# A change to a kernel

A Trainium2 kernel in raw Bass. Each change is traced through the code before it is run; then its result is given, and at the end why.

## The inputs

From the reference program:

~~~python
kernel_name = 'mk_rec_standalone_d1_rec_r8_b161b8'
~~~

The reference program's inputs, by name, type and shape:

~~~text
r_goby_idx: int32 [2048]
r_is_indel: int32 [2048]
r_matches_ref: int32 [2048]
r_from_seq: int32 [2048, 64]
r_to_seq: int32 [2048, 64]
r_count_fwd: int32 [2048]
r_count_rev: int32 [2048]
r_nwf_numbers: int32 [11, 2048, 32]
r_nwf_freqs: int32 [11, 2048, 32]
L0_rec_goby_emb: float32 [100, 4]
L0_rec_bool_emb: float32 [2, 2]
L0_rec_count_emb: float32 [12500, 5]
L0_rec_base_emb: float32 [85, 6]
L0_rec_seq_Wx: float32 [6, 256]
L0_rec_seq_Wh: float32 [64, 256]
L0_rec_seq_b: float32 [256]
L0_rec_nwf_num_emb: float32 [6, 1000, 4]
L0_rec_nwf_freq_emb: float32 [6, 1000, 4]
L0_rec_nwf_Wx: float32 [6, 8, 32]
L0_rec_nwf_Wh: float32 [6, 8, 32]
L0_rec_nwf_b: float32 [6, 32]
L0_rec_reduce_W: float32 [234, 64]
L0_rec_reduce_b: float32 [64]
~~~

## The kernel

This version passes the check below. Parts that the changes do not touch are left out, as marked.

~~~python
from contextlib import ExitStack
import numpy as np
import concourse.bass as bass
from concourse import mybir
F32 = mybir.dt.float32
BF16 = mybir.dt.bfloat16
I32 = mybir.dt.int32
I16 = mybir.dt.int16
ALU = mybir.AluOpType
ACT = mybir.ActivationFunctionType
P = 128
B = 2048
SLOTS = B // P
LANES = P
SEQ_T, NWF_T = 64, 32
SEQ_H, SEQ_E, VOCAB = 64, 6, 85
NWF_H, NWF_E, NWF_ROWS = 8, 8, 1000
FEATURES = 11
COLS = FEATURES * LANES
SETS = [(0, 2), (2, 2), (4, 2), (6, 2), (8, 1), (9, 2)]
NSETS = len(SETS)
OUT = 64
CH = 512
CELLS = []
for _r in range(NWF_T + 1):
    for _p in range(2):
        if _r < NWF_T:
            CELLS += [("seq", 2 * _r + _p, 0), ("seq", 2 * _r + _p, 1)]
        if _r:
            CELLS.append(("nwf", _r - 1, _p))
NCELLS = len(CELLS)
NUMBER = {x: n for n, x in enumerate(CELLS)}
NWF_AT = [(0, 512), (1024, 192)]
# ... lines 34 to 39 stand in the diff
        PAIRS += [[(_ty, _m, (0, 1)), (_ty, _m, (2, 3))] for _ty in range(2)]
    else:
        PAIRS.append([(_ty, _m, (0, 1, 2, 3)) for _ty in range(2)])
# ... lines 43 to 52 stand in the diff
    _first = NUMBER["seq", 2 * _r, 0]
# ... lines 54 to 61 stand in the diff
REST = FEATURES * NWF_H + SMALL_DIMS
X_ROWS = 9 * SEQ_E
C_ID, C_RED, C_DIAG, C_LOW, C_HIGH, C_SEQ, C_XP, C_BP, C_ALL = 0, 128, 192, 256, 257, 258, 259, 262, 265
def at_least(eng, sem, value):
    if value > 0:
        eng.wait_ge(sem, value)
def build(nc, goby_idx, is_indel, matches_ref, from_seq, to_seq, count_fwd, count_rev, numbers, freqs,
          goby_emb, bool_emb, count_emb, base_emb, seq_Wx, seq_Wh, seq_b, num_emb, freq_emb,
          nwf_Wx, nwf_Wh, nwf_b, reduce_W, reduce_b, consts, out):
    ctx = ExitStack()
    with ctx:
        def sb(name, shape, dt, stack=ctx):
            return stack.enter_context(nc.sbuf_tensor(name, shape, dt))
# ... lines 75 to 81 stand in the diff
        seq_wh = sb("seq_wh", [P, 4, SEQ_H], F32)
        seq_wx = sb("seq_wx", [P, 4, SEQ_H], BF16)
        seq_out_w = sb("seq_out_w", [P, OUT], F32)
        nwf_w = sb("nwf_w", [P, 2, NSETS, 4, 64], F32)
        nwf_bias = sb("nwf_bias", [P, NSETS * 4, 8, 8], BF16)
        ones = sb("ones", [P, CH], BF16)
        tab = sb("tab", [P, 3, 2 * NSETS, 32], BF16)
        seq_tab = sb("seq_tab", [P, 64], BF16)
# ... lines 90 to 92 left out
        nwf_rows = sb("nwf_rows", [P, NSETS * 4, 8], F32)
        bias_f = sb("bias_f", [P, NSETS * 32], F32)
        prep = ExitStack()
        nidx = FEATURES * SLOTS * NWF_T
        nwf_in = [sb(f"nwf_in{k}", [P, nidx], I32, prep) for k in range(2)]
        seq_in = [sb(f"seq_in{k}", [P, SLOTS * SEQ_T], I32, prep) for k in range(2)]
# ... lines 99 to 103 left out
        NT = 2 * NSETS + 1
# ... lines 105 to 107 left out
        XB = 4 * SEQ_H + NSETS * 32
# ... lines 109 to 115 left out
        tp = [prep.enter_context(nc.psum_tensor(f"tp{n}", [P, 4, LANES], BF16)) for n in range(4)]
# ... lines 117 to 125 left out
        s_few_idx = sem("s_few_idx")
        s_small_set = sem("s_small_set")
        s_digits = sem("s_digits")
        s_turned = sem("s_turned")
        s_evicted = sem("s_evicted")
        s_stored = [sem(f"s_stored{k}") for k in range(2)]
# ... lines 132 to 138 stand in the diff
        def turned_at(n, grp):
# ... lines 140 to 149 stand in the diff
            sp.wait_ge(s_evicted, groups_before[n + 1])
            if kind == "seq":
                for odd in range(2):
# ... lines 153 to 162 stand in the diff
            weight_dmas.append((seq_wh[base:base + 64, :, :].rearrange("p g u -> p (g u)"), seq_Wh))
            for n in range(9):
                weight_dmas.append((xb_f[base + SEQ_E * n:base + SEQ_E * (n + 1), 0:4 * SEQ_H], seq_Wx))
            weight_dmas.append((xb_f[base + X_ROWS:base + X_ROWS + 3, 0:4 * SEQ_H],
                                seq_b[None, :].to_broadcast([3, 4 * SEQ_H])))
            weight_dmas.append((xb_f[base:base + 3, 4 * SEQ_H:XB],
                                nwf_b.rearrange("m g -> (m g)")[None, :].to_broadcast([3, NSETS * 32])))
        for s in range(8):
            for base, w in ((0, nwf_Wh), (64, nwf_Wx)):
                row_dmas.append((nwf_rows[base + 8 * s:base + 8 * s + 8, :, :].rearrange(
                    "p (m g) u -> p m (g u)", m=NSETS), w.rearrange("m d c -> d m c")))
        for ty, src in enumerate((num_emb, freq_emb)):
            for m in range(NSETS):
                t = tab_f[:, 2 * m + ty, :].rearrange("p (a d) -> p a d", d=4)
                table_dmas.append((t[:, 0:7, :], src[m, 0:7 * P, :].rearrange("(a b) d -> b a d", b=P)))
                table_dmas.append((t[0:NWF_ROWS - 7 * P, 7, :], src[m, 7 * P:NWF_ROWS, :]))
        table_dmas.append((tab_f[0:VOCAB, 2 * NSETS, 0:SEQ_E], base_emb))
        for at, src in ((0, reduce_W[146:234, :]), (88, reduce_W[0:8, :]), (96, reduce_W[136:146, :]),
                        (106, reduce_b[None, :])):
            late_dmas.append((rest_w[at:at + src.shape[0], :], src))
        late_dmas.append((seq_out_w[:, :], reduce_W[8:136, :]))
        def gather_small(pool, places):
            for n, s in places:
                table = (goby_emb, bool_emb, bool_emb, count_emb, count_emb)[n]
                at, width = ((0, 4), (4, 2), (6, 2), (8, 5), (13, 5))[n]
                nc.gpsimd.indirect_dma_start(
                    out=small_rows[:, s, at:at + width], out_offset=None, in_=table,
# ... lines 190 to 193 left out
        with nc.Block() as block:
            @block.sync
            def _(sp):
                for n, src in enumerate((goby_idx, is_indel, matches_ref, count_fwd, count_rev)):
                    sp.dma_start(few_in[:, n, :], src.rearrange("(b s) -> b s", s=SLOTS)).then_inc(s_few, 16)
                for k, src in enumerate((from_seq, to_seq)):
                    sp.dma_start(seq_in[k][:, :], src.rearrange("(b s) t -> b (s t)", s=SLOTS)).then_inc(s_in[k], 16)
                sp.dma_start(cst[:, :], consts).then_inc(s_cst, 16)
                for k, src in enumerate((numbers, freqs)):
                    sp.dma_start(nwf_in[k][:, :].rearrange("p (j c) -> p j c", j=FEATURES),
# ... lines 204 to 217 left out
                for n in range(2):
                    sp.wait_ge(s_stored[n], 16 * stores_before(len(PASSES) + n))
                sp.wait_ge(s_rows, 16 * len(row_dmas))
            @block.scalar
            def _(act):
                for n, (k, kind) in enumerate(PASSES):
                    if n >= 2:
                        act.wait_ge(s_stored[n % 2], 16 * stores_before(n))
                    for grp in range(GROUPS[n]):
                        at = groups_before[n] + grp
                        act.wait_ge(s_turned, at + 1)
                        nc.scalar.copy(turned_at(n, grp), tp[at % 4][:, :, :]).then_inc(s_evicted, 1)
            @block.gpsimd
            def _(pool):
# ... lines 232 to 239 left out
            def _(dve):
# ... lines 241 to 246 left out
                nc.vector.memset(seq_tab[:, :], 0.0)
                nc.vector.memset(xb_f[:, :], 0.0).then_inc(s_zero, 1)
                def in_range(near, wrap, src, rows):
                    link(nc.vector.tensor_scalar(near, src, float(-rows), float(rows - 1), ALU.max, ALU.min))
                    link(nc.vector.tensor_scalar(wrap, near, 0.0, float(rows), ALU.is_lt, ALU.mult))
                    link(nc.vector.tensor_tensor(near, near, wrap, ALU.add))
                dve.wait_ge(s_few, 16 * 5)
                for n, rows in enumerate((100, 2, 2, 12500, 12500)):
                    in_range(few_f[:, n, :], few_idx[:, n, :], few_in[:, n, :], rows)
                nc.vector.tensor_copy(few_idx[:, :, :], few_f[:, :, :]).then_inc(s_few_idx, 1)
                dve.wait_ge(s_cst, 16)
                link(nc.vector.tensor_copy(ident_bf[:, :], cst[:, C_ID:C_ID + P]))
                for n, (k, kind) in enumerate(PASSES):
                    w = SLOTS * SEQ_T if k < 2 else nidx
                    if kind != "high":
# ... lines 262 to 266 left out
                    if kind == "seq":
                        last = nc.vector.tensor_copy(dig[n % 2][:, 0:w], near[:, 0:w])
                    else:
                        mask, bits = (127, LOW_BITS) if kind == "low" else (7 << 7, HIGH_BITS)
                        last = nc.vector.tensor_scalar(dig[n % 2][:, 0:w].bitcast(I16), near[:, 0:w], mask, bits,
                                                       ALU.bitwise_and, ALU.bitwise_or)
                    last.then_inc(s_digits, 1)
# ... lines 274 to 282 left out
                nc.vector.tensor_copy(tab[:, :, :, :], tab_p[:, :, 0:2 * NSETS, :])
                for j in range(3):
                    nc.vector.tensor_copy(
                        seq_tab[:, 3 * SEQ_E * j:3 * SEQ_E * (j + 1)].rearrange("p (i d) -> p i d", i=3),
                        tab_p[:, :, 2 * NSETS, 0:SEQ_E])
                nc.vector.memset(seq_tab[:, X_ROWS:X_ROWS + 3], 1.0)
                dve.wait_ge(s_weights, 16 * len(weight_dmas))
                in_parts(lambda part: xb_p[:, part, :], xb_f[:, :], xb_r[:, :])
                for at, n, mask in ((0, 4 * SEQ_H, C_XP), (4 * SEQ_H, NSETS * 32, C_BP)):
                    cols = slice(at, at + n)
                    link(nc.vector.tensor_scalar(xb_s[:, cols], xb_p[:, 0, cols], cst[:, mask:mask + 1], None, ALU.mult))
                    link(nc.vector.scalar_tensor_tensor(out=xb_t[:, cols], in0=xb_p[:, 1, cols],
                                                        scalar=cst[:, mask + 1:mask + 2], in1=xb_s[:, cols],
                                                        op0=ALU.mult, op1=ALU.add))
                    link(nc.vector.scalar_tensor_tensor(out=xb_s[:, cols], in0=xb_p[:, 2, cols],
                                                        scalar=cst[:, mask + 2:mask + 3], in1=xb_t[:, cols],
                                                        op0=ALU.mult, op1=ALU.add))
# ... lines 300 to 302 left out
            def _(pe):
                for n in range(len(PASSES)):
                    pe.wait_ge(s_digits, n + 1)
                    for grp in range(GROUPS[n]):
                        at = groups_before[n] + grp
                        if at >= 4:
                            pe.wait_ge(s_evicted, at - 3)
                        for q in range(4):
                            block_at = (4 * grp + q) * P
                            last = nc.tensor.transpose(tp[at % 4][:, q, :], dig[n % 2][:, block_at:block_at + P],
                                                       ident_bf[:, :])
                        last.then_inc(s_turned, 1)
        prep.close()
        work = ExitStack()
        seq_h = sb("seq_h", [P, 2, 3, CH], F32, work)
        nwf_h = [sb(f"nwf_h{k}", [P, 3, w], F32, work) for k, (_, w) in enumerate(NWF_AT)]
        seq_c = sb("seq_c", [P, 2, 2 * CH], F32, work)
        nwf_c = [sb(f"nwf_c{k}", [P, 2 * w], F32, work) for k, (_, w) in enumerate(NWF_AT)]
        nwf_x = sb("nwf_x", [P, 2, COLS], F32, work)
        seq_x = sb("seq_x", [P, X_RING, 2, CH], BF16, work)
        tok = sb("tok", [P, 2, 4 * CH], BF16, work)
        seq_hot = sb("seq_hot", [P, 2, 4 * CH], BF16, work)
        low = sb("low", [P, LOW_RING, 2, 4 * CH], BF16, work)
# ... lines 326 to 332 stand in the diff
        y_at, rest_at = 4 * LANES, 4 * LANES + SLOTS * OUT
# ... lines 334 to 356 stand in the diff
        tanh_ready = sem("tanh_ready")
        h_ready = sem("h_ready")
        h_swapped = {("seq", 0): sem("h_swapped_s0"), ("seq", 1): sem("h_swapped_s1"),
                     ("nwf", 0): sem("h_swapped_n0"), ("nwf", 1): sem("h_swapped_n1")}
        state_set = sem("state_set")
# ... lines 362 to 369 stand in the diff
        def width(n):
            kind, _, k = CELLS[n]
            return CH if kind == "seq" else NWF_AT[k][1]
        def h_blocks(n):
            kind, _, k = CELLS[n]
            return seq_h[:, k, :, :] if kind == "seq" else nwf_h[k][:, :, :]
# ... lines 376 to 381 stand in the diff
            sp.dma_start(tok[:, s % 2, :],
                         tok_dram[step:step + 1, 4 * k:4 * k + 4, :, :, :].rearrange("t h z o l -> t (h z o l)")
# ... lines 384 to 416 stand in the diff
            nc.vector.tensor_scalar(hot[:, p % HOT_RING, :, :].rearrange("p u c -> p (u c)"),
                                    low[:, p % LOW_RING, :, :].rearrange("p u c -> p (u c)"),
                                    cst[:, C_LOW:C_LOW + 1], None, ALU.is_equal).then_inc(hot_ready, 1)
        def look_up(pe, p):
            at_least(pe, hot_ready, p + 1)
            at_least(pe, kept_ready, p)
            for i, (ty, m, _) in enumerate(PAIRS[p % NPAIRS]):
                for part in range(3):
                    for g in range(4):
                        last = nc.tensor.matmul(e_ps[32 * g:32 * g + 32, i, :], tab[:, part, 2 * m + ty, :],
                                                hot[:, p % HOT_RING, i, g * CH:(g + 1) * CH],
# ... lines 428 to 475 stand in the diff
                        continue
                    for half in range(2):
                        rows = slice(64 * half, 64 * half + 64)
                        to = 64 * (half ^ swap)
                        last = nc.tensor.matmul(bank[to:to + 64, block, cols], lhs(half, block), rhs(rows),
                                                start=start, stop=stop)
                return last
            if kind == "seq":
                x = seq_x[:, (2 * step + k) % X_RING, :, :]
                every = slice(0, CH)
                tiles(lambda half, block: seq_wx[64 * half:64 * half + 64, place, :],
                      lambda rows: x[rows, 0, :], lambda rows: x[rows, 1, :], every, every, True, False)
                last = tiles(lambda half, block: seq_wh[64 * half:64 * half + 64, place, :],
                             lambda rows: h[rows, 0, :], lambda rows: h[rows, 2, :], every, every, False, True)
            else:
                at, w = NWF_AT[k]
                x = nwf_x[:, step % 2, :]
                ps, qs = SEGMENTS[k]
                for i in range(max(len(ps), len(qs))):
                    both = [s[i] if i < len(s) else None for s in (ps, qs)]
                    cols = [slice(s[1], s[1] + s[2]) if s else None for s in both]
                    def of(view, block):
                        if both[block] is None:
                            return None
                        return lambda rows: view(rows, block, both[block][1], both[block][2])
                    def bias_rhs(rows, block, a, c):
                        return ones[rows, 0:c]
                    def x_rhs(rows, block, a, c):
                        return x[rows, at + w * block + a:at + w * block + a + c]
                    def h_rhs(rows, block, a, c):
                        return h[rows, 2 * block, a:a + c]
                    tiles(lambda half, block: nwf_bias[64 * half:64 * half + 64, 4 * both[block][0] + place, :, :]
                          .rearrange("p s u -> p (s u)"),
                          of(bias_rhs, 0), of(bias_rhs, 1), cols[0], cols[1], True, False)
                    tiles(lambda half, block: nwf_w[64 * half:64 * half + 64, 1 - half, both[block][0], place, :],
# ... lines 511 to 540 stand in the diff
            at_least(act, h_ready, n - 1)
            nc.scalar.activation(tanh_c[:, n % 2, 0:w], c_of(n), ACT.Tanh).then_inc(tanh_ready, 1)
# ... lines 543 to 549 stand in the diff
            kind, _, k = CELLS[n]
            sp.wait_ge(h_ready, n + 1)
            for half in range(2):
                sp.dma_start(h_blocks(n)[64 * half:64 * half + 64, 2, :],
                             h_blocks(n)[64 - 64 * half:128 - 64 * half, 1, :]).then_inc(h_swapped[kind, k], 16)
        def place_nwf_w(dve, z, part):
            src = slice(64 * part, 64 * part + 64)
            row = 64 * (part ^ z)
            nc.vector.tensor_tensor(
                nwf_w[row:row + 64, z, :, :, :].rearrange("p m g (s u) -> p (m g) s u", u=8),
# ... lines 560 to 575 stand in the diff
            queue.wait_ge(h_ready, NUMBER[kind, step, k] + 1)
            queue.wait_ge(h_swapped[kind, k], 32 * NWF_T)
            for block in range(2):
                queue.dma_start(h_dram[:, :, at + w * block:at + w * (block + 1)].rearrange("s u c -> (s u) c"),
                                nwf_h[k][:, 2 * block, :]).then_inc(h_in_dram[k], 16)
            queue.wait_ge(h_in_dram[k], 32)
            for j in range(at // LANES, (at + 2 * w) // LANES):
                queue.dma_start(rest[NWF_H * j:NWF_H * j + NWF_H, :, :],
                                h_dram[:, :, j * LANES:(j + 1) * LANES].rearrange("s u b -> u s b")
                                ).then_inc(rest_here, 16)
        with nc.Block() as block:
            @block.sync
# ... lines 588 to 611 stand in the diff
                                 ).then_inc(rest_here, 16)
                for part in range(2):
                    regroup_h(sp, part)
                for z in range(2):
                    sp.wait_ge(y_ready, z + 1)
                    sp.dma_start(out.rearrange("(b s) o -> b s o", s=SLOTS)[:, 8 * z:8 * z + 8, :],
                                 y[:, 8 * z:8 * z + 8, :]).then_inc(y_stored, 16)
                sp.wait_ge(y_stored, 32)
            @block.vector
            def _(dve):
                nc.vector.tensor_copy(nwf_bias[:, :, :, :],
                                      bias_f[:, :].rearrange("p (c u) -> p c u", u=8)[:, :, None, :]
# ... lines 624 to 643 stand in the diff
                    dve.wait_ge(y_summed, z + 1)
                    nc.vector.tensor_scalar(y[:, 8 * z:8 * z + 8, :].rearrange("b s o -> b (s o)"), e_ps[:, z, :],
                                            0.0, None, ALU.max).then_inc(y_ready, 1)
            @block.gpsimd
            def _(pool):
                nc.gpsimd.memset(seq_h[:, :, :, :], 0.0)
                nc.gpsimd.memset(seq_c[:, :, :], 0.0)
                for k in range(2):
                    nc.gpsimd.memset(nwf_h[k][:, :, :], 0.0)
# ... lines 653 to 722 stand in the diff
                for k in range(2):
                    pe.wait_ge(h_swapped["seq", k], 32 * SEQ_T)
                for s in range(SLOTS):
                    k, block, at = s // 8, 2 * (s % 8 // 4), s % 4 * LANES
                    nc.tensor.matmul(y_ps[s // 8][:, s % 8, :], seq_h[:, k, block, at:at + LANES], seq_out_w[:, :],
                                     start=(s % 8 == 0), stop=False, skip_group_check=True)
                pe.wait_ge(rest_here, 16 * (4 + FEATURES))
                for s in range(SLOTS):
                    last = nc.tensor.matmul(y_ps[s // 8][:, s % 8, :], rest[:, s, :], rest_w[:, :],
                                            start=False, stop=(s % 8 == 7), skip_group_check=True)
                    if s % 8 == 7:
                        last.then_inc(y_summed, 1)
        work.close()
def constants():
# ... lines 737 to 739 left out
    quarter, high, dim = p // 32, (p % 32) // 4, p % 4
    for ty in range(2):
        c[p, C_RED + 32 * ty + 8 * quarter + 4 * ty + dim] = 1.0
    c[:, C_DIAG:C_DIAG + 64] = (p[:, None] % 64) // 8 == np.arange(64)[None, :] // 8
    c[:, C_LOW] = LOW_BASE + p
    c[:, C_HIGH] = HIGH_BASE * 2.0 ** high
# ... lines 746 to 756 left out
def kernel(**inputs):
# ... lines 758 to 761 left out
    for name in _INS:
        a = np.ascontiguousarray(inputs[name])
        arrays[f"in_{name}"] = a
        args.append(nc.dram_tensor(f"in_{name}", a.shape, mybir.dt.from_np(a.dtype), kind="ExternalInput").ap())
    c = constants()
    arrays["in_consts"] = c
    args.append(nc.dram_tensor("in_consts", c.shape, F32, kind="ExternalInput").ap())
    args.append(nc.dram_tensor("out_y", (B, OUT), F32, kind="ExternalOutput").ap())
# ... lines 770 to 772 left out
~~~

## The check

Each version is built for the chip and then run in the instruction-level simulator with its race detector on. The run must end, and the outputs must be finite and agree with the reference within bounds. A version can fail by a data race, a semaphore race, a deadlock, NaN or inf, wrong values, a read of memory that it has not written, or a refusal by the build. The simulator fills memory that was never written with NaN and refuses most reads of bytes that still belong to an earlier tile. The race detector takes semaphore waits and drains, with what follows from them, as order. Queue order serves between TensorE's matmuls and transposes, except in the row-tile case below; on another engine it does not order a compute instruction's write after an earlier compute instruction's read, whatever the distance. It also counts as data races, when nothing orders them, two engines on one PSUM bank and 32-partition quadrant, reads included; two matmuls from different row tiles of one tiling mode into one bank and quadrant; and two Pool instructions in which different Q7 cores both read or both write the same 16 partitions, the cores being counted from each operand's start partition. A wait on an engine's compute instruction covers its earlier compute instructions. Most reads of SBUF or PSUM bytes last written under another tensor's name are refused, padding included.

## Change 1, to the kernel above

~~~diff
--- before.py
+++ after.py
@@ -34,6 +34,7 @@
 SEGMENTS = [([(0, 0, 256), (1, 256, 256)], [(2, 0, 256), (3, 256, 256)]),
             ([(4, 0, 128), (5, 128, 64)], [(5, 0, 192)])]
 GATES = [(2, ACT.Tanh), (0, ACT.Sigmoid), (1, ACT.Sigmoid), (3, ACT.Sigmoid)]
+FORGET = 2
 PAIRS = []
 for _m, (_f, _n) in enumerate(SETS):
     if _n == 2:
@@ -43,10 +44,14 @@
 NPAIRS = len(PAIRS)
 ALL_PAIRS = NPAIRS * NWF_T
 SET_LAST = [max(j for j, pair in enumerate(PAIRS) if pair[0][1] == m) for m in range(NSETS)]
-def stored_as(unit):
-    ty, m, quads = unit
-    return FEATURES * ty + 2 * m - (m == 5) + quads[0] // 2
+STORED = [[0, 1, 2, 3, 5, 4], [4, 0, 1, 2, 3, 5]]
+def set_at(ty, m):
+    return sum(SETS[k][1] for k in STORED[ty][:STORED[ty].index(m)])
+def stored_pair(j):
+    ty, m, quads = PAIRS[j][0]
+    return (FEATURES * ty + set_at(ty, m)) // 2
 PAIRS_AT = [[] for _ in CELLS]
+SETS_AT = [[] for _ in CELLS]
 for _r in range(NWF_T):
     _j = NPAIRS * _r
     _share = [3, 3, 3, 2] if _r == 0 else [2, 2, 2, 2, 2, 1]
@@ -54,8 +59,25 @@
     for _k, _n in enumerate(_share):
         PAIRS_AT[_first + _k] = list(range(_j, _j + _n))
         _j += _n
-LOW_RING, HIGH_RING, HOT_RING, KEPT_RING, X_RING = 3, 3, 2, 2, 6
-AHEAD = 4
+        SETS_AT[_first + _k + 1] += [(_r, m) for m in range(NSETS)
+                                     if _j - _n <= NPAIRS * _r + SET_LAST[m] < _j]
+AHEAD, X_RING = 2, 3
+LOW_RING, HIGH_RING, HOT_RING, KEPT_RING = 3, 4, 2, 4
+def later_seq(n):
+    kind, step, k = CELLS[n]
+    s = 2 * step + k + AHEAD
+    return s if kind == "seq" and s < 2 * SEQ_T else None
+LAST = NCELLS - 1
+LAST_SEQ = NUMBER["seq", SEQ_T - 1, 1]
+USES = [("sx", _s) for _s in range(AHEAD)]
+for _n in range(NCELLS):
+    USES += [("x", _r, _m) for _r, _m in SETS_AT[_n]]
+    USES += [("gate", _n, 0), ("gate", _n, 1), ("gate", _n, 3)]
+    if later_seq(_n) is not None:
+        USES.append(("sx", later_seq(_n)))
+    if _n == LAST_SEQ + 1:
+        USES.append(("small",))
+USE = {x: n for n, x in enumerate(USES)}
 LOW_BASE, LOW_BITS = 128.0, 0x4300
 HIGH_BASE, HIGH_BITS = 2.0, 0x4000
 SMALL_DIMS = 19
@@ -75,7 +97,7 @@
         def sem(name):
             return ctx.enter_context(nc.semaphore(name))
         low_dram = nc.dram_tensor("low_digits", [NWF_T, 2 * FEATURES, 4, CH], BF16, kind="Internal").ap()
-        high_dram = nc.dram_tensor("high_digits", [NWF_T, 2 * FEATURES, 4, CH], BF16, kind="Internal").ap()
+        high_dram = nc.dram_tensor("high_digits", [NWF_T, FEATURES, 4, 2, CH], BF16, kind="Internal").ap()
         tok_dram = nc.dram_tensor("seq_tokens", [SEQ_T, SLOTS // 2, 2, 2, LANES], BF16, kind="Internal").ap()
         h_dram = nc.dram_tensor("last_h", [SLOTS, NWF_H, COLS], F32, kind="Internal").ap()
         cst = sb("cst", [P, C_ALL], F32)
@@ -132,7 +154,7 @@
         s_chain = sem("s_chain")
         PASSES = [(0, "seq"), (1, "seq"), (2, "low"), (2, "high"), (3, "low"), (3, "high")]
         GROUPS = [2] * 2 + [FEATURES] * 4
-        STORES = [2] * 2 + [4] * 4
+        STORES = [2] * 2 + [4, 8] * 2
         groups_before = [sum(GROUPS[:n]) for n in range(len(PASSES) + 1)]
         def stores_before(n):
             return sum(STORES[m] for m in range(n) if m % 2 == n % 2)
@@ -140,10 +162,9 @@
             flat = turned[n % 2][:, :]
             if n < 2:
                 return flat[:, grp * CH:(grp + 1) * CH].rearrange("p (q l) -> p q l", q=4)
-            if grp == 8:
-                return flat[:, 8 * CH:9 * CH].rearrange("p (q l) -> p q l", q=4)
-            at, i = ((grp // 2) * 2 * CH, grp % 2) if grp < 8 else (9 * CH, grp - 9)
-            return flat[:, at:at + 2 * CH].rearrange("p (q i l) -> p q i l", q=4, i=2)[:, :, i, :]
+            ty, m = PASSES[n][0] - 2, [m for m, (f, count) in enumerate(SETS) if f <= grp < f + count][0]
+            at, count = set_at(ty, m) * CH, SETS[m][1]
+            return flat[:, at:at + count * CH].rearrange("p (q i l) -> p q i l", q=4, i=count)[:, :, grp - SETS[m][0], :]
         def store_pass(sp, n):
             k, kind = PASSES[n]
             half = turned[n % 2]
@@ -153,10 +174,17 @@
                     sp.dma_start(tok_dram[:, :, k, odd, :], half[64 * odd:64 * odd + 64, 0:8 * LANES]
                                  .rearrange("p (h l) -> p h l", h=8)).then_inc(s_stored[n % 2], 16)
             else:
-                dram = low_dram if kind == "low" else high_dram
                 for r in range(4):
-                    sp.dma_start(dram[:, FEATURES * (k - 2):FEATURES * (k - 1), r, :],
-                                 half[32 * r:32 * r + 32, :].rearrange("p (u c) -> p u c", c=CH)
+                    rows = half[32 * r:32 * r + 32, :]
+                    if kind == "low":
+                        sp.dma_start(low_dram[:, FEATURES * (k - 2):FEATURES * (k - 1), r, :],
+                                     rows.rearrange("p (u c) -> p u c", c=CH)).then_inc(s_stored[n % 2], 16)
+                        continue
+                    whole, one, pairs = (0, 10, 0) if k == 2 else (1, 0, 6)
+                    sp.dma_start(high_dram[:, pairs:pairs + 5, r, :, :].rearrange("t j u c -> t j (u c)"),
+                                 rows[:, whole * CH:(whole + 10) * CH].rearrange("p (j c) -> p j c", j=5)
+                                 ).then_inc(s_stored[n % 2], 16)
+                    sp.dma_start(high_dram[:, 5, r, k - 2, :], rows[:, one * CH:(one + 1) * CH]
                                  ).then_inc(s_stored[n % 2], 16)
         weight_dmas, row_dmas, table_dmas, late_dmas = [], [], [], []
         for base in (0, 64):
@@ -326,7 +354,7 @@
         high = sb("high", [P, HIGH_RING, 2, CH], BF16, work)
         hot = sb("hot", [P, HOT_RING, 2, 4 * CH], BF16, work)
         kept = sb("kept", [P, KEPT_RING, 2, CH], F32, work)
-        gates = [sb(f"gate{g}", [P, 2, 2 * CH], F32, work) for g in range(4)]
+        gates = {g: sb(f"gate{g}", [P, 2, 2 * CH], F32, work) for g in (0, 1, 3)}
         ig = sb("ig", [P, 2, 2 * CH], F32, work)
         tanh_c = sb("tanh_c", [P, 2, 2 * CH], F32, work)
         end = low[:, :, :, :].rearrange("p a b c -> p (a b c)").bitcast(F32)
@@ -334,23 +362,20 @@
         small = end[:, 0:y_at]
         y = end[:, y_at:rest_at].rearrange("b (s o) -> b s o", s=SLOTS)
         rest = end[0:REST, rest_at:rest_at + B].rearrange("k (s b) -> k s b", s=SLOTS)
-        g_ps = [work.enter_context(nc.psum_tensor(f"g_ps{n}", [P, 2, CH], F32)) for n in range(2)]
+        ab = [work.enter_context(nc.psum_tensor(f"ab{n}", [P, 2, CH], F32)) for n in range(2)]
+        f_ps = work.enter_context(nc.psum_tensor("f_ps", [P, 2, CH], F32))
         e_ps = work.enter_context(nc.psum_tensor("e_ps", [P, 2, CH], F32))
-        x_ps = work.enter_context(nc.psum_tensor("x_ps", [P, 256], F32))
-        sx_ps = work.enter_context(nc.psum_tensor("sx_ps", [P, CH], F32))
         tok_here = [sem(f"tok_here{n}") for n in range(2)]
         seq_hot_ready = sem("seq_hot_ready")
-        sx_ready = sem("sx_ready")
-        sx_done = sem("sx_done")
+        ab_ready = sem("ab_ready")
+        ab_done = sem("ab_done")
+        f_ready = sem("f_ready")
+        f_done = sem("f_done")
         low_here = [sem(f"low_here{n}") for n in range(LOW_RING)]
         high_here = [sem(f"high_here{n}") for n in range(HIGH_RING)]
         hot_ready = sem("hot_ready")
         looked_up = sem("looked_up")
         kept_ready = sem("kept_ready")
-        kept_used = sem("kept_used")
-        nwf_x_done = sem("nwf_x_done")
-        gate_ready = sem("gate_ready")
-        gate_done = sem("gate_done")
         ig_ready = sem("ig_ready")
         c_scaled = sem("c_scaled")
         c_ready = sem("c_ready")
@@ -362,8 +387,6 @@
         nwf_w_ready = sem("nwf_w_ready")
         h_in_dram = [sem(f"h_in_dram{c}") for c in range(2)]
         rest_here = sem("rest_here")
-        small_turned = sem("small_turned")
-        small_ready = sem("small_ready")
         y_summed = sem("y_summed")
         y_ready = sem("y_ready")
         y_stored = sem("y_stored")
@@ -376,6 +399,11 @@
         def c_of(n):
             kind, _, k = CELLS[n]
             return seq_c[:, k, :] if kind == "seq" else nwf_c[k][:, :]
+        def begin_use(pe, what):
+            at_least(pe, ab_done, USE[what] - 1)
+            return ab[USE[what] % 2]
+        def ab_is_done(eng, what):
+            at_least(eng, ab_done, USE[what] + 1)
         def load_tokens(sp, s):
             step, k = divmod(s, 2)
             at_least(sp, seq_hot_ready, s - 1)
@@ -384,33 +412,33 @@
                          .to_broadcast([P, 4 * CH])).then_inc(tok_here[s % 2], 16)
         def seq_compare(dve, s):
             at_least(dve, tok_here[s % 2], 16 * (s // 2 + 1))
-            at_least(dve, sx_ready, 2 * (s - 1))
+            if s >= 2:
+                at_least(dve, ab_ready, USE["sx", s - 2] + 1)
             nc.vector.tensor_scalar(seq_hot[:, s % 2, :], tok[:, s % 2, :], cst[:, C_SEQ:C_SEQ + 1], None,
                                     ALU.is_equal).then_inc(seq_hot_ready, 1)
-        def seq_lookup(pe, s, q):
+        def seq_lookup(pe, s):
             at_least(pe, seq_hot_ready, s + 1)
-            at_least(pe, sx_done, 2 * s + q)
+            to = begin_use(pe, ("sx", s))
             view = seq_hot[:, s % 2, :].rearrange("p (q h z l) -> p q h z l", q=2, h=2, z=2)
-            for z in range(2):
-                last = nc.tensor.matmul(sx_ps[64 * z:64 * z + 64, :], seq_tab[:, :], view[:, q, :, z, :],
-                                        start=True, stop=True)
-            last.then_inc(sx_ready, 1)
-        def seq_store_x(act, s, q):
-            at_least(act, sx_ready, 2 * s + q + 1)
-            nc.scalar.copy(seq_x[:, s % X_RING, q, :], sx_ps[:, :]).then_inc(sx_done, 1)
+            for q in range(2):
+                for z in range(2):
+                    last = nc.tensor.matmul(to[64 * z:64 * z + 64, q, :], seq_tab[:, :], view[:, q, :, z, :],
+                                            start=True, stop=True)
+            last.then_inc(ab_ready, 1)
+        def seq_store_x(act, s):
+            act.wait_ge(ab_ready, USE["sx", s] + 1)
+            nc.scalar.copy(seq_x[:, s % X_RING, :, :], ab[USE["sx", s] % 2][:, :, :]).then_inc(ab_done, 1)
         def load_pair(sp, p):
             step, j = divmod(p, NPAIRS)
-            one, other = [stored_as(u) for u in PAIRS[j]]
-            both = slice(one, other + 1, other - one)
+            k = stored_pair(j)
             at_least(sp, hot_ready, p - LOW_RING + 1)
             sp.dma_start(low[:, p % LOW_RING, :, :],
-                         low_dram[step:step + 1, both, :, :].rearrange("t u r c -> t u (r c)")
+                         low_dram[step:step + 1, 2 * k:2 * k + 2, :, :].rearrange("t u r c -> t u (r c)")
                          .to_broadcast([P, 2, 4 * CH])).then_inc(low_here[p % LOW_RING], 16)
             at_least(sp, kept_ready, p - HIGH_RING + 1)
-            for g in range(4):
-                sp.dma_start(high[32 * g:32 * g + 32, p % HIGH_RING, :, :],
-                             high_dram[step:step + 1, both, g, :]
-                             .to_broadcast([32, 2, CH])).then_inc(high_here[p % HIGH_RING], 16)
+            sp.dma_start(high[:, p % HIGH_RING, :, :].rearrange("p u c -> p (u c)"),
+                         high_dram[step, k, :, None, :, :].rearrange("g o u c -> g o (u c)")
+                         .to_broadcast([4, 32, 2 * CH])).then_inc(high_here[p % HIGH_RING], 16)
         def compare_pair(dve, p):
             at_least(dve, low_here[p % LOW_RING], 16 * (p // LOW_RING + 1))
             at_least(dve, looked_up, p - HOT_RING + 1)
@@ -428,48 +456,51 @@
                                                 start=(part == 0), stop=(part == 2))
             last.then_inc(looked_up, 1)
         def keep_wanted(dve, p):
-            at_least(dve, high_here[p % HIGH_RING], 4 * 16 * (p // HIGH_RING + 1))
+            at_least(dve, high_here[p % HIGH_RING], 16 * (p // HIGH_RING + 1))
             at_least(dve, looked_up, p + 1)
-            at_least(dve, kept_used, p - KEPT_RING + 1)
+            if p >= KEPT_RING:
+                r, j = divmod(p - KEPT_RING, NPAIRS)
+                dve.wait_ge(ab_ready, USE["x", r, PAIRS[j][0][1]] + 1)
             nc.vector.scalar_tensor_tensor(out=kept[:, p % KEPT_RING, :, :].rearrange("p u c -> p (u c)"),
                                            in0=high[:, p % HIGH_RING, :, :].rearrange("p u c -> p (u c)"),
                                            scalar=cst[:, C_HIGH:C_HIGH + 1],
                                            in1=e_ps[:, :, :].rearrange("p u c -> p (u c)"),
                                            op0=ALU.is_equal, op1=ALU.mult).then_inc(kept_ready, 1)
-        def x_done_before(r, m):
-            return NSETS * r + m
-        def bring(pe, p):
-            r, j = divmod(p, NPAIRS)
-            at_least(pe, kept_ready, p + 1)
-            for i, (ty, m, quads) in enumerate(PAIRS[j]):
-                if ty == 0 and quads[0] == 0:
-                    at_least(pe, nwf_x_done, x_done_before(r, m))
-                n = SETS[m][1] * LANES
-                for k, q in enumerate(quads):
-                    last = nc.tensor.matmul(x_ps[32 * q:32 * q + 32, 0:n],
-                                            cst[:, C_RED + 32 * ty:C_RED + 32 * ty + 32],
-                                            kept[:, p % KEPT_RING, i, k * n:(k + 1) * n],
-                                            start=(ty == 0), stop=(ty == 1))
-            last.then_inc(kept_used, 1)
+        def set_input(pe, r, m):
+            first, last_pair = SET_LAST[m] - (SETS[m][1] == 2), SET_LAST[m]
+            at_least(pe, kept_ready, NPAIRS * r + last_pair + 1)
+            to = begin_use(pe, ("x", r, m))
+            n = SETS[m][1] * LANES
+            units = [(ty, k, q, p, i) for p in range(first, last_pair + 1)
+                     for i, (ty, _, quads) in enumerate(PAIRS[p]) for k, q in enumerate(quads)]
+            for ty, k, q, p, i in units:
+                last = nc.tensor.matmul(to[32 * q:32 * q + 32, 0, 0:n], cst[:, C_RED + 32 * ty:C_RED + 32 * ty + 32],
+                                        kept[:, (NPAIRS * r + p) % KEPT_RING, i, k * n:(k + 1) * n],
+                                        start=(ty == 0), stop=(ty == 1))
+            last.then_inc(ab_ready, 1)
         def store_x(act, r, m):
             f, count = SETS[m]
-            at_least(act, kept_used, NPAIRS * r + SET_LAST[m] + 1)
+            what = ("x", r, m)
+            act.wait_ge(ab_ready, USE[what] + 1)
             nc.scalar.copy(nwf_x[:, r % 2, f * LANES:(f + count) * LANES],
-                           x_ps[:, 0:count * LANES]).then_inc(nwf_x_done, 1)
+                           ab[USE[what] % 2][:, 0, 0:count * LANES]).then_inc(ab_done, 1)
         def gate(pe, n, g):
             kind, step, k = CELLS[n]
             place = GATES[g][0]
-            bank = g_ps[g % 2]
             h = h_blocks(n)
             if g == 0:
                 if kind == "seq":
-                    at_least(pe, sx_done, 2 * (2 * step + k) + 2)
+                    ab_is_done(pe, ("sx", 2 * step + k))
                 else:
-                    at_least(pe, nwf_x_done, x_done_before(step, 4 if k == 0 else 6))
+                    ab_is_done(pe, ("x", step, 3 if k == 0 else 5))
                 if step:
                     at_least(pe, h_ready, NUMBER[kind, step - 1, k] + 1)
                     at_least(pe, h_swapped[kind, k], 32 * step)
-            at_least(pe, gate_done, 4 * n + g - 1)
+            if g == FORGET:
+                at_least(pe, c_ready, n)
+                bank = f_ps
+            else:
+                bank = begin_use(pe, ("gate", n, g))
             def tiles(lhs, rhs_p, rhs_q, cols_p, cols_q, start, stop):
                 for block, rhs, cols, swap in ((0, rhs_p, cols_p, 0), (1, rhs_q, cols_q, 1)):
                     if rhs is None:
@@ -511,30 +542,39 @@
                           of(x_rhs, 0), of(x_rhs, 1), cols[0], cols[1], False, False)
                     last = tiles(lambda half, block: nwf_w[64 * half:64 * half + 64, half, both[block][0], place, :],
                                  of(h_rhs, 0), of(h_rhs, 1), cols[0], cols[1], False, True)
-            last.then_inc(gate_ready, 1)
+            last.then_inc(f_ready if g == FORGET else ab_ready, 1)
         def activate(act, n, g):
             w = width(n)
-            at_least(act, gate_ready, 4 * n + g + 1)
-            at_least(act, (ig_ready, ig_ready, c_scaled, h_ready)[g], n - 1)
+            what = ("gate", n, g)
+            act.wait_ge(ab_ready, USE[what] + 1)
+            at_least(act, h_ready if g == 3 else ig_ready, n - 1)
             nc.scalar.activation(gates[g][:, n % 2, 0:2 * w].rearrange("p (b c) -> p b c", b=2),
-                                 g_ps[g % 2][:, :, 0:w], GATES[g][1]).then_inc(gate_done, 1)
+                                 ab[USE[what] % 2][:, :, 0:w], GATES[g][1]).then_inc(ab_done, 1)
+        def activate_f(act, n):
+            w = width(n)
+            act.wait_ge(f_ready, n + 1)
+            nc.scalar.activation(f_ps[:, :, 0:w], f_ps[:, :, 0:w], GATES[FORGET][1]).then_inc(f_done, 1)
         def input_product(pool, n):
             w = 2 * width(n)
-            at_least(pool, gate_done, 4 * n + 2)
+            ab_is_done(pool, ("gate", n, 1))
             at_least(pool, c_ready, n - 1)
             nc.gpsimd.tensor_tensor(ig[:, n % 2, 0:w], gates[0][:, n % 2, 0:w], gates[1][:, n % 2, 0:w],
                                     ALU.mult).then_inc(ig_ready, 1)
+        def by_blocks(view, n):
+            return view.rearrange("p (b c) -> p b c", b=2)
         def scale_c(dve, n):
-            w = 2 * width(n)
+            w = width(n)
             if n == 0:
                 dve.wait_ge(state_set, 1)
-            at_least(dve, gate_done, 4 * n + 3)
-            nc.vector.tensor_tensor(c_of(n), c_of(n), gates[2][:, n % 2, 0:w], ALU.mult).then_inc(c_scaled, 1)
+            dve.wait_ge(f_done, n + 1)
+            nc.vector.tensor_tensor(f_ps[:, :, 0:w], by_blocks(c_of(n), n), f_ps[:, :, 0:w],
+                                    ALU.mult).then_inc(c_scaled, 1)
         def add_c(dve, n):
-            w = 2 * width(n)
-            at_least(dve, c_scaled, n + 1)
-            at_least(dve, ig_ready, n + 1)
-            nc.vector.tensor_tensor(c_of(n), c_of(n), ig[:, n % 2, 0:w], ALU.add).then_inc(c_ready, 1)
+            w = width(n)
+            dve.wait_ge(c_scaled, n + 1)
+            dve.wait_ge(ig_ready, n + 1)
+            nc.vector.tensor_tensor(by_blocks(c_of(n), n), by_blocks(ig[:, n % 2, 0:2 * w], n), f_ps[:, :, 0:w],
+                                    ALU.add).then_inc(c_ready, 1)
         def tanh_of(act, n):
             w = 2 * width(n)
             at_least(act, c_ready, n + 1)
@@ -543,7 +583,7 @@
         def new_h(pool, n):
             w = 2 * width(n)
             at_least(pool, tanh_ready, n + 1)
-            at_least(pool, gate_done, 4 * n + 4)
+            ab_is_done(pool, ("gate", n, 3))
             nc.gpsimd.tensor_tensor(h_blocks(n)[:, 0:2, :].rearrange("p b c -> p (b c)"),
                                     gates[3][:, n % 2, 0:w], tanh_c[:, n % 2, 0:w], ALU.mult).then_inc(h_ready, 1)
         def swap_h(sp, n):
@@ -560,16 +600,9 @@
                 nwf_rows[src, :, None, :].to_broadcast([64, NSETS * 4, 8, 8]),
                 cst[src, None, C_DIAG:C_DIAG + 64].rearrange("p o (s u) -> p o s u", u=8)
                 .to_broadcast([64, NSETS * 4, 8, 8]), ALU.mult).then_inc(nwf_w_ready, 1)
-        def later_seq(n):
-            kind, step, k = CELLS[n]
-            s = 2 * step + k + AHEAD
-            return s if kind == "seq" and s < 2 * SEQ_T else None
-        def pair_ends(p):
-            r, j = divmod(p, NPAIRS)
-            return (r, SET_LAST.index(j)) if j in SET_LAST else None
-        LAST = NCELLS - 1
-        LAST_SEQ = NUMBER["seq", SEQ_T - 1, 1]
-        PREFETCH = 2
+        def load_later(sp, p):
+            if p < ALL_PAIRS:
+                load_pair(sp, p)
         def regroup_h(queue, part):
             kind, step, k = "nwf", NWF_T - 1, part
             at, w = NWF_AT[k]
@@ -588,24 +621,23 @@
             def _(sp):
                 for s in range(2):
                     load_tokens(sp, s)
-                for p in range(PREFETCH):
+                for p in range(LOW_RING):
                     load_pair(sp, p)
-                for s in range(2, AHEAD):
-                    load_tokens(sp, s)
                 for dst, src in late_dmas:
                     sp.dma_start(dst, src).then_inc(s_late, 16)
+                for s in range(2, 4):
+                    load_tokens(sp, s)
                 for n in range(NCELLS):
-                    if later_seq(n) is not None:
-                        load_tokens(sp, later_seq(n))
-                    for i, p in enumerate(PAIRS_AT[n]):
-                        if p + PREFETCH < ALL_PAIRS:
-                            load_pair(sp, p + PREFETCH)
-                        if i == 0 and n:
-                            swap_h(sp, n - 1)
-                    if not PAIRS_AT[n]:
-                        swap_h(sp, n - 1)
+                    if n >= 2:
+                        swap_h(sp, n - 2)
+                    for p in PAIRS_AT[n]:
+                        load_later(sp, p + LOW_RING)
+                    s = later_seq(n)
+                    if s is not None and s + 2 < 2 * SEQ_T:
+                        load_tokens(sp, s + 2)
+                swap_h(sp, LAST - 1)
                 swap_h(sp, LAST)
-                sp.wait_ge(small_ready, 1)
+                ab_is_done(sp, ("small",))
                 for s in range(4):
                     sp.dma_start(rest[FEATURES * NWF_H:REST, s::4, :],
                                  small[32 * s:32 * s + SMALL_DIMS, :].rearrange("d (q b) -> d q b", q=4)
@@ -624,20 +656,22 @@
                                       .to_broadcast([P, NSETS * 4, 8, 8])).then_inc(nwf_w_ready, 1)
                 for s in range(AHEAD):
                     seq_compare(dve, s)
+                compare_pair(dve, 0)
                 for n in range(NCELLS):
-                    if n:
-                        for p in PAIRS_AT[n - 1][-1:]:
-                            keep_wanted(dve, p)
                     if n < 4:
                         place_nwf_w(dve, *divmod(n, 2))
                     pairs = PAIRS_AT[n]
-                    for p in pairs[:1]:
-                        compare_pair(dve, p)
+                    for p in pairs[:-1]:
+                        keep_wanted(dve, p)
+                        compare_pair(dve, p + 1)
+                    if len(pairs) == 1:
+                        keep_wanted(dve, pairs[0])
+                    if pairs and pairs[-1] + 1 < ALL_PAIRS:
+                        compare_pair(dve, pairs[-1] + 1)
                     if later_seq(n) is not None:
                         seq_compare(dve, later_seq(n))
-                    for i, p in enumerate(pairs[1:]):
-                        keep_wanted(dve, pairs[i])
-                        compare_pair(dve, p)
+                    if len(pairs) > 1:
+                        keep_wanted(dve, pairs[-1])
                     scale_c(dve, n)
                     add_c(dve, n)
                 for z in range(2):
@@ -653,70 +687,64 @@
                     last = nc.gpsimd.memset(nwf_c[k][:, :], 0.0)
                 last.then_inc(state_set, 1)
                 for n in range(NCELLS):
+                    if later_seq(n) is not None:
+                        pool.wait_ge(seq_hot_ready, later_seq(n) + 1)
+                    input_product(pool, n)
                     if n:
                         new_h(pool, n - 1)
-                    input_product(pool, n)
                     gather_small(pool, SMALL[EARLY + LATE * n:EARLY + LATE * (n + 1)])
                 new_h(pool, LAST)
             @block.scalar
             def _(act):
                 for s in range(AHEAD):
-                    for q in range(2):
-                        seq_store_x(act, s, q)
+                    seq_store_x(act, s)
                 for n in range(NCELLS):
+                    for r, m in SETS_AT[n]:
+                        store_x(act, r, m)
+                    activate(act, n, 0)
                     if n:
                         tanh_of(act, n - 1)
-                    activate(act, n, 0)
                     activate(act, n, 1)
-                    if n and PAIRS_AT[n - 1] and pair_ends(PAIRS_AT[n - 1][-1]):
-                        store_x(act, *pair_ends(PAIRS_AT[n - 1][-1]))
-                    activate(act, n, 2)
+                    activate_f(act, n)
+                    activate(act, n, 3)
                     if later_seq(n) is not None:
-                        seq_store_x(act, later_seq(n), 0)
-                    activate(act, n, 3)
-                    for p in PAIRS_AT[n][:-1]:
-                        if pair_ends(p):
-                            store_x(act, *pair_ends(p))
-                    if later_seq(n) is not None:
-                        seq_store_x(act, later_seq(n), 1)
+                        seq_store_x(act, later_seq(n))
                     if n == LAST_SEQ + 1:
-                        act.wait_ge(small_turned, 1)
+                        act.wait_ge(ab_ready, USE[("small",)] + 1)
                         act.wait_ge(hot_ready, ALL_PAIRS)
-                        nc.scalar.copy(small, sx_ps[:, :]).then_inc(small_ready, 1)
+                        nc.scalar.copy(small, ab[USE[("small",)] % 2][:, 0, :]).then_inc(ab_done, 1)
                 tanh_of(act, LAST)
             @block.tensor
             def _(pe):
                 for s in range(AHEAD):
-                    for q in range(2):
-                        seq_lookup(pe, s, q)
+                    seq_lookup(pe, s)
                 pe.wait_ge(state_set, 1)
                 for n in range(NCELLS):
                     if n == NUMBER["nwf", 0, 0]:
                         pe.wait_ge(nwf_w_ready, 5)
                     pairs = PAIRS_AT[n]
-                    gate(pe, n, 0)
-                    gate(pe, n, 1)
                     for p in pairs[:1]:
                         look_up(pe, p)
-                    gate(pe, n, 2)
-                    if n:
-                        for p in PAIRS_AT[n - 1][-1:]:
-                            bring(pe, p)
+                    for r, m in SETS_AT[n]:
+                        set_input(pe, r, m)
+                    gate(pe, n, 0)
+                    for p in pairs[1:-1]:
+                        look_up(pe, p)
+                    gate(pe, n, 1)
+                    gate(pe, n, FORGET)
+                    if len(pairs) > 1:
+                        look_up(pe, pairs[-1])
+                    gate(pe, n, 3)
                     if later_seq(n) is not None:
-                        seq_lookup(pe, later_seq(n), 0)
-                    gate(pe, n, 3)
-                    for i, p in enumerate(pairs[1:]):
-                        look_up(pe, p)
-                        bring(pe, pairs[i])
-                    if later_seq(n) is not None:
-                        seq_lookup(pe, later_seq(n), 1)
-                    if n == LAST_SEQ:
+                        seq_lookup(pe, later_seq(n))
+                    if n == LAST_SEQ + 1:
                         pe.wait_ge(s_gather, 16 * len(SMALL))
+                        to = begin_use(pe, ("small",))
                         rows = small_rows[:, :, :].rearrange("b s d -> b (s d)")
                         for q in range(4):
-                            last = nc.tensor.transpose(sx_ps[:, q * LANES:(q + 1) * LANES], rows[:, q * P:(q + 1) * P],
+                            last = nc.tensor.transpose(to[:, 0, q * LANES:(q + 1) * LANES], rows[:, q * P:(q + 1) * P],
                                                        cst[:, C_ID:C_ID + P])
-                        last.then_inc(small_turned, 1)
+                        last.then_inc(ab_ready, 1)
                 y_ps = [e_ps[:, z, :].rearrange("b (s o) -> b s o", s=8) for z in range(2)]
                 pe.wait_ge(s_late, 16 * len(late_dmas))
                 pe.wait_ge(h_ready, LAST_SEQ + 1)
~~~

### Trace

1. The hunks, in order.
 - Tables: `FORGET = 2`, `STORED`, `set_at`, `stored_pair`, `SETS_AT`, `USES`/`USE`. Rings: X 6→3, HIGH 3→4, KEPT 2→4, AHEAD 4→2.
 - DRAM: `high_dram` becomes [32, 11, 4, 2, 512]; `STORES` becomes 2,2,4,8,4,8; `turned_at` and `store_pass` follow.
 - PSUM: `ab0`, `ab1` and `f_ps` replace `g_ps`, `x_ps` and `sx_ps`. `gate2` in SBUF goes.
 - Semaphores: `ab_ready`, `ab_done`, `f_ready`, `f_done` replace the per-purpose ones.
 - Helpers: `set_input` replaces `bring`; the forget gate works in place in `f_ps`; one DMA loads a high pair.
 - Schedules of SP, DVE, Pool, ACT and PE are rewritten, the `small` transposes included.

2. Space. PSUM: `ab0`, `ab1`, `f_ps` and `e_ps` take two 2 KiB banks each, 8 of 8. SBUF per partition: X_RING −6144 B, HIGH_RING +2048, KEPT_RING +8192, one gate −8192, in all −4096 B. Both fit.

3. Do stored units agree with loaded pairs? The pairs are j0,1 for set 0, 2,3 set 1, 4,5 set 2, 6,7 set 3, 8 set 4, 9,10 set 5. For type 0 `set_at` gives 0,2,4,6 for sets 0–3, 8 for set 5, 10 for set 4. Type 1 starts at unit 11: set 4 at 11, then 12,14,16,18 and set 5 at 20. `stored_pair` gives 0–4 and 6–10, and 5 for j=8, whose units 10 and 11 are both types of set 4. `store_pass` for k=2 puts units 0–9 in pairs 0–4 and unit 10 in `[:, 5, r, 0, :]`. For k=3, `whole, one, pairs = 1, 0, 6` puts units 12–21 in pairs 6–10 and unit 11 in slot 1. That is 8 DMAs per high pass, as `STORES` says.

4. Is the new high load legal? Destination `high[:, slot]` is [128, 1024]; the source is [4, 1, 1024] broadcast to [4, 32, 1024]. Both hold 131072 elements in the same walk, partition 32g+o taking row g, and the destination's partitions come from dim 0 alone. Elsewhere the printed copies have equal ranks on both sides. Whether the builder accepts unequal ranks is not on the page; this stays a residual risk. The count is right: one DMA gives 16, and `keep_wanted` waits 16·(p//4+1). Load p+4 waits `kept_ready` ≥ p+1, so two loads of one slot never share its semaphore in flight.

5. Does the order of `USES` match PE and ACT? PE does per cell: set inputs, gates 0, 1, FORGET, 3, then sx, then small. Without FORGET that is the list. ACT does store_x, 0, (tanh), 1, (f), 3, sx, small, the same order. `begin_use` waits `ab_done >= USE-1`, so use u−2, the last one in that buffer, has been evicted. First numbers: sx0=0, sx1=1, gate(0,0)=2, gate(0,1)=3, gate(0,3)=4, sx2=5; gate(0,0) waits 1, sx2 waits 4. Each semaphore has one incrementing engine. PE and ACT never hold the same `ab` bank together.

6. `f_ps`: PE waits `c_ready >= n`, the end of `add_c(n-1)`, its last reader. ACT waits `f_ready` n+1, DVE waits `f_done` n+1, then `add_c` waits `c_scaled`. Each DVE instruction has one PSUM input and fp32 data, legal by the Trainium skill's PSUM page. Does `add_c(n)` overwrite c while an older tanh reads it? `ig_ready` n+1 follows gate(n,1) on ACT, which follows `tanh_of(act, n - 1)`; it does not. The RAW on c by `scale_c` follows `c_ready` through PE and ACT.

7. Set inputs. Row 0 shares 3,3,3,2 give set 0 at cell 1, sets 1,2 at 2, sets 3,4 at 3, set 5 at 4. Later rows put sets 0–5 one cell after their last pair; for r=31 set 5 falls at cell 190 of 192. The matmuls of `set_input` start on type 0 and accumulate type 1 in each quadrant. They write 128 rows, columns 0:n, which `store_x` reads. nwf (r,0) waits x(r,3) and (r,1) waits x(r,5), both earlier in PE order. `nwf_x[r % 2]` is overwritten after `ab_ready` of x(r,m), which covers PE's gates of nwf row r−2.

8. Does KEPT_RING 4 hang? keep(p) waits the set of p−4.
 - Cell 1: keep(4), keep(5) wait x(0,0), issued in cell 1 before gate 0.
 - Cell 2: keep(6), keep(7) wait x(0,1); keep(8) waits x(0,2); both come before that cell's gates.
 - Cell 3: keep(10) waits x(0,3).
 - Later rows: pairs 8,9 in the fifth cell need set 2 (fourth cell); pair 10 needs set 3 (fifth cell); 12 needs set 4 (sixth); 13,14 need set 5, in the next row's first cell.
 All are earlier or equal cells ahead of the blocking gate.

9. Lookups in cell 0: compare 0, look_up 0, keep 0, compare 1, look_up 1, keep 1, compare 2. compare(3) needs load 3, waiting `hot_ready` 1, and `looked_up` 2. seq_compare(2) follows; PE runs look_up(2) after the forget gate, then keep(2), scale, add. Load 5 needs `hot_ready` 3 and `kept_ready` 2, both met without scale. A one-pair cell has look_up(10), keep(10), compare(11), loaded a cell earlier. No cycle.

10. SP and the swaps. Cell 2 is ("seq", 1, 0), so it needs swap_h(0), first in SP's trip n=2. SP's trip 1 waits for compare 5, keep 4 and seq_compare(3), all before DVE's scale of cell 1. new_h(0) is in Pool's trip 1, after tanh(0), in ACT's trip 1. Distance 2 is the shortest between cells of one chain, so swap_h(n−2) arrives in time. Pool's added wait on `seq_hot_ready` is met by DVE before its scale of that cell. The last trip does swap 189, and swaps 190 and 191 follow the loop.

11. Reuse. `seq_x` ring 3: store s waits PE's lookup s, after the gates of s−2 and so of s−3. `seq_hot`: compare s waits use sx(s−2). `gates`: `ig_ready` or `h_ready` n−1 covers cell n−2. new_h(n) waits gate(n,3) done, after all h reads; the older swap was waited on by gate 0. Row tiles: in block 0 half 0 goes to rows 0–63, in block 1 to 64–127, so two row tiles never meet in one bank and quadrant.

12. `small`: LAST_SEQ is 188, so PE transposes in cell 189 into `ab`. ACT waits `hot_ready` 352; compare(351) is in DVE's trip 188. The copy into `low`'s bytes therefore follows every read of `low`, and SP waits `ab_done`. Use x(31,5) follows in both orders. The gather split `EARLY`, `LATE` is left out; the wait is a cell later than before. The final matmuls use `e_ps` after set_input waited keep(351).

13. Forecast. No ordering, indexing or liveness fault was found. The riskiest new access is the in-place forget gate in `f_ps`, shared by three engines, closed by `at_least(pe, c_ready, n)` with `f_ready`, `f_done` and `c_scaled`. What remains open is the builder's view of the [128, 1024] against [4, 32, 1024] copy. A pass is expected.

Verdict before the run: it passes the check (chance of passing: 77 in 100).

### Result

The version passed the check. It also gave the right result on a Trainium2 chip.

## Why change 1 passed

A near version deadlocked:

~~~text
DeadlockException: Deadlock detected!
simulate(): machine quiescent with 8 timeline(s) still parked — deadlock:
  Core 0: DVE waits for PE, PE waits for DVE.
  Core 0: DVE is stuck at I-3107 (TensorScalarPtr, kernel.py:464): ab_ready (Sem123) is 11 and must be >= 12. PE I-11915 (Matmult, kernel.py:477) would add 1, but comes 33 instructions after I-11881, where PE is stuck; 885 more instructions would add to it.
  Core 0: PE is stuck at I-11881 (EventSemaphore, just before kernel.py:454): hot_ready (Sem134) is 7 and must be >= 8. DVE I-3110 (TensorScalarPtr, kernel.py:445) would add 1, but comes 2 instructions after I-3107, where DVE is stuck; 344 more instructions would add to it.
[cut]
~~~

From that version to this one:

~~~diff
--- before.py
+++ after.py
@@ -724,9 +724,11 @@
                         pe.wait_ge(nwf_w_ready, 5)
                     pairs = PAIRS_AT[n]
-                    for p in pairs[:-1] or pairs:
+                    for p in pairs[:1]:
                         look_up(pe, p)
                     for r, m in SETS_AT[n]:
                         set_input(pe, r, m)
                     gate(pe, n, 0)
+                    for p in pairs[1:-1]:
+                        look_up(pe, p)
                     gate(pe, n, 1)
                     gate(pe, n, FORGET)
~~~

The place most likely to break is cell 2 of row 0, which holds pairs 6, 7 and 8. With `KEPT_RING` at 4, `keep_wanted(dve, 6)` reuses the slot of pair 2. It therefore waits for `USE["x", 0, 1] + 1`; that use is number 11, so `ab_ready` must reach 12. DVE runs `compare_pair(dve, p + 1)` after `keep_wanted(dve, p)`, so compare 7 stands behind keep 6. PE must therefore issue set input (0, 1) before anything that waits for compare 7.

The near version looked up `pairs[:-1] or pairs`, here 6 and 7, ahead of the `set_input` loop. Its message fits: DVE is stuck with `ab_ready` at 11, needing 12, and PE with `hot_ready` at 7, needing 8, which is `look_up(pe, 7)`.

Here only `for p in pairs[:1]` precedes `set_input`, and `for p in pairs[1:-1]` follows `gate(pe, n, 0)`. `look_up(pe, 6)` needs only compare 6 and keep 5, and keep 5 waits for set input (0, 0) of cell 1. The two forms differ only in cells with three pairs, which are cells 0 to 2 of row 0; in cells 0 and 1 the extra lookup needs only compare 1 and keep 0, or compare 4 and keep 3, and those keeps wait for no set input.

The rule comes from the code's waits and each engine's program order; the message shows the cycle.

The trace in hindsight. Step 8 came closest to deciding it: it lists the set inputs that most of the keeps wait for, with correct numbers. Its closing, "ahead of the blocking gate", leaves the deciding order unstated, because the danger was a lookup ahead of `set_input`, not a gate. Step 9 runs only cell 0 of the three-pair cells, where no keep waits for a set input yet, so cell 2 was never walked. The result settles step 4's doubt about the [128, 1024] against [4, 32, 1024] copy, which builds and gives right values in the simulator and on the chip. Step 12 rested on the left-out `EARLY` and `LATE` for the gathers; the pass agrees with it.

To carry over. When a ring's reuse wait moves to a step that runs later on the consumer's engine, walk the fullest cell in both program orders, and check that the consumer issues that step before any wait on work queued behind the blocked producer.
